# A change to a kernel

A Trainium2 kernel in raw Bass. Each change is traced through the code before it is run; then its result is given, and at the end why.

## The inputs

The reference program's inputs, by name, type and shape:

~~~text
x: float32 [50000, 128]
src: int32 [12500]
dst: int32 [12500]
edge_attr_128: float32 [12500, 128]
edge_attr_20: float32 [12500, 20]
edge_weight: float32 [12500]
L0_gnn_bn_weight: float32 [128]
L0_gnn_bn_bias: float32 [128]
L0_gnn_bn_mean: float32 [128]
L0_gnn_bn_var: float32 [128]
L0_gnn_t: float32 []
L0_gnn_W1: float32 [128, 256]
L0_gnn_b1: float32 [256]
L0_gnn_ln_weight: float32 [256]
L0_gnn_ln_bias: float32 [256]
L0_gnn_W2: float32 [256, 128]
L0_gnn_b2: float32 [128]
L1_gnn_w1: float32 [128, 128]
L1_gnn_b1: float32 [128]
L1_gnn_w2: float32 [128, 128]
L1_gnn_b2: float32 [128]
L1_gnn_gamma: float32 [128]
L1_gnn_beta: float32 [128]
L2_gnn_W_in2f: float32 [128, 128]
L2_gnn_W_f1: float32 [20, 128]
L2_gnn_b_f1: float32 [128]
L2_gnn_W_f2: float32 [128, 128]
L2_gnn_b_f2: float32 [128]
L2_gnn_W_o1: float32 [128, 128]
L2_gnn_b_o1: float32 [128]
L2_gnn_W_o2: float32 [128, 128]
L2_gnn_b_o2: float32 [128]
L3_gnn_W1l: float32 [128, 128]
L3_gnn_b1l: float32 [128]
L3_gnn_W1r: float32 [128, 128]
L3_gnn_W2l: float32 [128, 128]
L3_gnn_b2l: float32 [128]
L3_gnn_W2r: float32 [128, 128]
~~~

## The kernel

This version passes the check below. Parts that the changes do not touch are left out, as marked.

~~~python
import concourse.bass as bass
import numpy as np
from concourse import mybir
from contextlib import ExitStack
F32, BF16, I32 = mybir.dt.float32, mybir.dt.bfloat16, mybir.dt.int32
ALU, ACT, AX = mybir.AluOpType, mybir.ActivationFunctionType, mybir.AxisListType
N, E, D, RBF = 50000, 12500, 128, 20
P, R = 125, 4
G = P * R
NG, EG = N // G, E // G
SPLIT = 112
U = 4
EPS = 1e-5
NOWHERE = 100000
# ... lines 15 to 25 stand in the diff
    def __init__(self, k, c):
        self.k, self.c = k, c
        self.slot = c % U
# ... lines 29 to 36 left out
def wait(eng, sem, at, per=1, late=0, base=0):
# ... lines 38 to 64 left out
    def __init__(self, nc):
        self.nc, self.taken = nc, []
    def sem(self, name):
        self.taken.append(self.nc.alloc_semaphore(name=name))
        return self.taken[-1]
# ... lines 70 to 75 left out
def sem_list(K, name, n=U):
    return [K.sem(f"{name}{i}") for i in range(n)]
def setup(nc, K, I):
    def keep(name, shape, dt=F32):
        return K.ctx.enter_context(nc.sbuf_tensor(name, shape, dt))
    def sem(name):
        return K.sem(name)
    K.ident = keep("ident", [128, 128])
    K.eps, K.one, K.tiny = keep("eps", [128, 1]), keep("one", [128, 1]), keep("tiny", [128, 1])
    K.bn_sum, K.fold, K.bs, K.bo = keep("bn_sum", [128, 2]), keep("fold", [128, 8]), keep("bs", [128, 1]), keep("bo", [128, 1])
    K.last = keep("last", [P, EG, R])
    K.spc, K.alone = keep("spc", [128, 128]), keep("alone", [128, 128])
    K.ones3 = keep("ones3", [128, 128], BF16)
    K.ones_all = K.ones3
    K.col = {n: i for i, n in enumerate(COLS)}
    K.cols = keep("cols", [128, len(COLS)])
    K.mats = keep("mats", [128, 1920])
    K.W1c, K.W2 = K.mats[:, 0:256], K.mats[:, 256:512].rearrange("p (h n) -> p h n", h=2)
    K.wi = {n: i for i, n in enumerate(WEIGHTS)}
    K.bo2_rows = K.mats[:, 1792:1920]
    K.wf1 = keep("wf1", [RBF, 128])
    K.bias, K.bias_y, K.bias_o = keep("bias", [128, 640], BF16), keep("bias_y", [128, 512], BF16), keep("bias_o", [128, 512], BF16)
# ... lines 98 to 103 stand in the diff
                                                         ("from_", "first_", "of_h3", "to_s", "to_d", "d_slot")]
    K.c = lambda n: K.cols[:, K.col[n]:K.col[n] + 1]
    K.W = lambda n: K.mats[:, 512 + 128 * K.wi[n]:640 + 128 * K.wi[n]]
    with ExitStack() as ctx:
        def tmp(name, shape, dt=F32):
            return ctx.enter_context(nc.sbuf_tensor(name, shape, dt))
        rows_ = tmp("brows", [128, 640])
        part = [tmp(f"bpart{i}", [128, 640], BF16) for i in range(3)]
        rest = [tmp(f"brest{i}", [128, 640]) for i in range(2)]
# ... lines 113 to 115 left out
        consts, made, sq, split, wide, slots = sem("consts"), sem("made"), sem("sq"), sem("split"), sem("wide"), sem("slots")
# ... lines 117 to 156 left out
                def link(ins):
                    chain[0] += 1
                    ins.then_inc(made, 1)
                    dve.wait_ge(made, chain[0])
# ... lines 161 to 210 left out
def gather_rows(nc, pool, data, table, idx, sem, before=lambda g: None):
# ... lines 212 to 216 left out
def steps(n, stages):
    lag = max(s[0] for s in stages)
    for i in range(n + lag):
        for late, stage in stages:
            if 0 <= i - late < n:
                stage(i - late)
def past(eng, sem, t, per=1):
    if t >= 0:
        eng.wait_ge(sem, (t + 1) * per)
def past_slot(eng, sems, t, per):
    if t >= 0:
        eng.wait_ge(sems[t % len(sems)], (t // len(sems) + 1) * per)
# ... lines 229 to 240 left out
def gen_all(nc, K, out):
    ctx = ExitStack()
    def sb(n, shape, dt=F32, k=2):
        return [ctx.enter_context(nc.sbuf_tensor(f"g_{n}{i}", shape, dt)) for i in range(k)]
    def sem(n):
        return K.sem(f"g_{n}")
# ... lines 247 to 258 left out
    with ctx:
        X = sb("x", [128, G], k=NX)
        HT, SQ, Z, ZT = sb("hT", [128, G]), sb("sq", [P, R, 256]), sb("z", [P, R, 256]), sb("zT", [128, 2, G])
# ... lines 262 to 277 left out
        xsT, hn, xdT, xdc, m2, ms, lg, mx0, mx, c1, d1, d2, ex, me, den, num, lden, inv, ag, ha, same, pens = [sem(n) for n in (
            "xsT", "hn", "xdT", "xdc", "m2", "ms", "lg", "mx0", "mx", "c1", "d1", "d2", "ex", "me", "den", "num", "lden", "inv",
            "ag", "ha", "same", "pens")]
        noded, map_init, map_set, map_got = [sem(n) for n in ("noded", "map_init", "map_set", "map_got")]
        with nc.Block() as block:
# ... lines 283 to 412 left out
                def log(q):
                    past(act, red, q)
                    past(act, rs, q - 2)
                    nc.scalar.activation(LS[q % 2][:, :], SS[q % 2][:, :], ACT.Ln, bias=K.eps[0:P, :], scale=1.0 / 256).then_inc(ls, 1)
# ... lines 417 to 466 left out
            def _(dve):
# ... lines 468 to 500 left out
                def positive(q, g):
                    i = g % 2
                    past(dve, m2, g)
                    nc.vector.tensor_scalar(MS[i][:, :], MS[i][:, :], 0.0, 1e-7, ALU.max, ALU.add).then_inc(ms, 1)
# ... lines 505 to 546 left out
                def join(q, g):
# ... lines 548 to 552 left out
                nc.vector.memset(K.same[:, E:E + 1], 0.0)
                walk(seq, [(-5, "edge", maximum), (1, "all", reduce), (-4, "edge", fall), (4, "all", reduce_o), (-1, "edge", share),
# ... lines 555 to 560 stand in the diff
        seq.append(("node", t))
        if t >= 7 and t % 4 == 3:
# ... lines 563 to 567 left out
    ctx = ExitStack()
    with ctx:
        def sb(n, shape, dt=F32, k=2):
            return [ctx.enter_context(nc.sbuf_tensor(f"gin_{n}{i}", shape, dt)) for i in range(k)]
        def sem(n):
            return K.sem(f"gin_{n}")
        X, HR = sb("x", [P, 2 * R, D], k=4), sb("hr", [P, 2 * R, D], k=3)
        XE, HE, XS = sb("xe", [P, R, D]), sb("he", [P, R, D]), sb("xs", [P, R, D], k=4)
        XT, UT, SUM = sb("xT", [128, G]), sb("uT", [128, G]), sb("sum", [128, G])
# ... lines 577 to 579 left out
        now, before = sb("now", [EG, G], I32, k=1)[0], sb("before", [EG, G], I32, k=1)[0]
        place, start, run, zeros = [sb(n, [EG, G], k=1)[0] for n in ("place", "start", "run", "zeros")]
        ends, tops = sb("ends", [1, EG + 1], k=1)[0], sb("tops", [1, EG + 1], k=1)[0]
        pX, pU, pR, pS = K.ps[0:2], K.ps[2:4], K.ps[4:7], K.ps[7]
        xin, ein, got, kept, stored, stored_e = [sem_list(K, f"gin_{n}", k) for n, k in (
# ... lines 585 to 590 stand in the diff
        def out_of(q):
            kind, t = seq[q]
            return HR[t // 2 % 3][:, t % 2 * R:t % 2 * R + R, :] if kind == "node" else HE[t % 2][:, :, :]
        with nc.Block() as block:
# ... lines 595 to 617 left out
                def keep(q):
                    kind, g = seq[q]
                    if kind == "dst":
                        past_slot(sp, got, g, 16 * R)
                        move(sp, slots_of(K.xs1, g), flat(XS[g % 4]), kept[g % 4])
# ... lines 623 to 650 left out
            def _(pe):
                def turn_s(q):
                    kind, g = seq[q]
                    if kind == "dst":
                        past_slot(pe, got, g, 16 * R)
                        past(pe, scan, g - 1)
                        past(pe, made, 7)
                        for j in range(R):
                            m = nc.tensor.transpose(pS[:, P * j:P * j + P], XS[g % 4][:, j, :], K.ident[0:P, 0:P])
                        m.then_inc(sT, 1)
                def turn_x(q):
# ... lines 662 to 670 left out
                def first(q):
# ... lines 672 to 675 left out
                    row = t if kind == "node" else 0
                    other = mask[:, :] if kind == "node" else K.same[:, G * t + 1:G * t + G + 1]
                    nc.tensor.matmul(pU[q % 2][:, 0:G], neg[:, row:row + 1].to_broadcast([128, 128]), other, start=False, stop=True).then_inc(u, 1)
                def back(q):
# ... lines 680 to 685 stand in the diff
                def turn_count(n):
                    if n == 0:
                        past(pe, made, 4)
                        nc.tensor.transpose(pS[0:1, 0:EG], start[:, G - 1:G], K.ident[0:EG, 0:EG]).then_inc(turned, 1)
                    else:
                        past(pe, made, 6)
                        nc.tensor.transpose(pS[0:EG, 256:257], tops[0:1, 0:EG], K.ident[0:1, 0:1]).then_inc(turned, 1)
                past(pe, masked, 2)
# ... lines 694 to 699 stand in the diff
                        turn_s(i + 1)
# ... lines 701 to 713 left out
                def square(q):
                    past(act, hp, q)
                    past(act, acc, q - 2)
                    nc.scalar.activation(QR[q % 2][:, :], pR[q % 3][0:P, :], ACT.Square).then_inc(sq, 1)
# ... lines 718 to 728 left out
            def _(dve):
# ... lines 730 to 751 left out
                def link(ins):
                    chain[0] += 1
                    ins.then_inc(made, 1)
                    dve.wait_ge(made, chain[0])
# ... lines 756 to 781 left out
                                        N - 0.5, None, ALU.is_gt).then_inc(masked, 1)
# ... lines 783 to 788 stand in the diff
                        sums(i + 1)
# ... lines 790 to 800 left out
class Fold:
    def __init__(self, nc, K, pm, pa):
        self.nc, self.K, self.pm, self.pa = nc, K, pm, pa
        self.made, self.sq, self.e, self.ln, self.pc, self.hm = [K.sem(f"bn_{n}") for n in ("made", "sq", "e", "ln", "pc", "hm")]
        self.c = [K.fold[:, i:i + 1] for i in range(8)]
    def on_vector(self, dve):
        nc, K, c, n = self.nc, self.K, self.c, 1.0 / N
        chain = [0]
        def link(ins):
            chain[0] += 1
            ins.then_inc(self.made, 1)
            dve.wait_ge(self.made, chain[0])
# ... lines 813 to 823 left out
        link(nc.vector.tensor_scalar(c[5], K.c("bo1"), 0.0, LOG2, ALU.max, ALU.subtract))
# ... lines 825 to 829 left out
    def on_scalar(self, act):
        nc, K, c = self.nc, self.K, self.c
# ... lines 832 to 839 left out
        nc.scalar.activation(c[6], c[7], ACT.Ln, bias=K.one[:, :]).then_inc(self.ln, 1)
    def on_tensor(self, pe):
        nc, K = self.nc, self.K
# ... lines 843 to 849 stand in the diff
        self.sq_rows = ctx.enter_context(nc.sbuf_tensor(f"{name}_sq", [P, R, width], F32))
        self.s, self.l, self.r = [[ctx.enter_context(nc.sbuf_tensor(f"{name}_{n}{i}", [P, R], F32)) for i in range(2)] for n in "slr"]
        self.squared, self.summed, self.logged, self.root = [K.sem(f"{name}_{n}") for n in ("squared", "summed", "logged", "root")]
    def square(self, act, k, rows_, ready):
        past(act, ready, k)
        past(act, self.summed, k - 1)
        self.nc.scalar.activation(self.sq_rows[:, :, :].rearrange("p r d -> p (r d)"), rows_, ACT.Square).then_inc(self.squared, 1)
# ... lines 857 to 860 left out
    def reduce_of(self, dve):
        return lambda k: self.reduce(dve, k)
    def log_of(self, act):
        return lambda k: self.log(act, k)
    def log(self, act, k):
        past(act, self.summed, k)
        past(act, self.root, k - 2)
        self.nc.scalar.activation(self.l[k % 2][:, :], self.s[k % 2][:, :], ACT.Ln, bias=self.K.eps[0:P, :],
                                  scale=1.0 / self.width).then_inc(self.logged, 1)
    def exp(self, act, k, used):
        past(act, self.logged, k)
        past(act, used, k - 2)
        self.nc.scalar.activation(self.r[k % 2][:, :], self.l[k % 2][:, :], ACT.Exp, scale=-0.5).then_inc(self.root, 1)
    def times(self, k):
        return spread_cols(self.r[k % 2][:, :], self.width)
def flat(tile):
    return tile[:, :, :].rearrange("p r d -> p (r d)")
def slots_of(table, k, base=0):
    return table[base + G * k:base + G * k + G, :].rearrange("(p r) d -> p (r d)", p=P)
def banked(bank):
    return bank[0:P, :].rearrange("p (r d) -> p r d", r=R)
class Pairs:
    def __init__(self, nc, K, name, ctx):
        self.nc, self.K = nc, K
        self.sq_rows = ctx.enter_context(nc.sbuf_tensor(f"{name}_sq", [P, 2 * R, D], F32))
        self.s, self.l, self.r = [[ctx.enter_context(nc.sbuf_tensor(f"{name}_{n}{i}", [P, 2 * R], F32)) for i in range(2)] for n in "slr"]
        self.squared, self.summed, self.logged, self.root = [K.sem(f"{name}_{n}") for n in ("squared", "summed", "logged", "root")]
    def square(self, act, k, rows_, ready, per):
        past(act, ready, k, per)
        past(act, self.summed, k - 1)
        self.nc.scalar.activation(flat(self.sq_rows), rows_, ACT.Square).then_inc(self.squared, 1)
# ... lines 892 to 895 left out
    def log(self, act, k):
        past(act, self.summed, k)
        past(act, self.root, k - 2)
        self.nc.scalar.activation(self.l[k % 2][:, :], self.s[k % 2][:, :], ACT.Ln, bias=self.K.eps[0:P, :],
                                  scale=1.0 / D).then_inc(self.logged, 1)
    def exp(self, act, k, used):
        past(act, self.logged, k)
        past(act, used, k - 2)
        self.nc.scalar.activation(self.r[k % 2][:, :], self.l[k % 2][:, :], ACT.Exp, scale=-0.5).then_inc(self.root, 1)
    def times(self, k):
        return self.r[k % 2][:, :].rearrange("p (r o) -> p r o", o=1).to_broadcast([P, 2 * R, D])
# ... lines 907 to 910 left out
class Nodes:
    def __init__(self, nc, K, out, name, ctx, first, count, banks, outs=3):
        def sb(n, shape, dt=F32, k=2):
            return [ctx.enter_context(nc.sbuf_tensor(f"{name}_{n}{i}", shape, dt)) for i in range(k)]
        def sem(n):
            return K.sem(f"{name}_{n}")
        self.nc, self.K, self.table, self.begin, self.count = nc, K, out, first, count
        self.pH, self.pA, self.pX, self.pU, self.pC = banks
        self.outs = outs
        self.X, self.H, self.OUT = [sb(n, [P, 2 * R, D], k=k) for n, k in (("x", 3), ("h", 3), ("out", outs))]
        self.A, self.B = sb("a", [P, 2 * R, D]), sb("b", [P, 2 * R, D])
        self.BT, self.XT, self.HT = sb("bT", [128, G]), sb("x3T", [128, G]), sb("h3T", [128, G])
        self.na, self.nb, self.nc_ = [Pairs(nc, K, f"{name}_{n}", ctx) for n in ("na", "nb", "nc")]
        self.xin, self.stored = sem_list(K, f"{name}_xin", 3), sem_list(K, f"{name}_stored", outs)
        (self.hT, self.bt, self.back, self.a, self.x2, self.b, self.x3, self.x3T, self.xt, self.u, self.ht, self.cs, self.done) = [
            sem(n) for n in ("hT", "bt", "back", "a", "x2", "b", "x3", "x3T", "xt", "u", "ht", "cs", "done")]
        self.freed = self.done
# ... lines 928 to 966 left out
    def hidden(self, pe, k, h):
        if k < self.count:
            t = 2 * k + h
            past(pe, self.xt, t)
            past(pe, self.ht, t - 1)
            self.nc.tensor.matmul(self.pU[:, 0:G], self.K.W("W1rT"), self.XT[h][:, :], start=True, stop=True).then_inc(self.u, 1)
# ... lines 973 to 986 stand in the diff
            t = 2 * k + h
            past(act, self.hT, t)
            past(act, self.back, t - 2)
            self.nc.scalar.activation(self.BT[h][:, :], self.pH[:, 0:G], ACT.Relu, bias=self.K.bo[:, :], scale=self.K.bs[:, :]).then_inc(self.bt, 1)
    def copy_x3(self, act, k, h):
        if k < self.count:
# ... lines 993 to 1005 stand in the diff
    def log_a(self, act, k):
# ... lines 1007 to 1067 left out
    def __init__(self, nc, K, out, name, ctx, first, count, banks):
        super().__init__(nc, K, out, name, ctx, first, count, banks, 2)
        self.WAS = [ctx.enter_context(nc.sbuf_tensor(f"{name}_was{i}", [P, 2 * R, D], F32)) for i in range(1)]
        self.SET = [ctx.enter_context(nc.sbuf_tensor(f"{name}_set{i}", [P, 2 * R], I32)) for i in range(2)]
        self.win, self.isset, self.freed = sem_list(K, f"{name}_win", 1), K.sem(f"{name}_isset"), K.sem(f"{name}_freed")
# ... lines 1073 to 1105 left out
    ctx = ExitStack()
# ... lines 1107 to 1138 left out
def edges_first(nc, K, CR, rounds):
    name, last = "ef", EG - 1
    ctx = ExitStack()
    with ctx:
        def sb(n, shape, dt=F32, k=2):
            return [ctx.enter_context(nc.sbuf_tensor(f"{name}_{n}{i}", shape, dt)) for i in range(k)]
        def sem(n):
            return K.sem(f"{name}_{n}")
        X, H, HS_ = sb("x", [P, R, D], k=3), sb("h", [P, R, D], k=3), sb("hs", [P, R, D], k=4)
        F, EW, SR = sb("f", [RBF, G], k=3), sb("ew", [128, G], k=4), sb("sr", [P, G], I32, k=4)
        BT, XT, AB, SP, WT, SUM, MT = [sb(n, [128, G]) for n in ("bT", "x2T", "ab", "sp", "wT", "sum", "mT")]
        A, X2, MR, SEL = sb("a", [P, R, D]), sb("x2", [P, R, D], k=3), sb("mr", [P, R, D]), sb("sel", [P, R, G])
        RM = sb("rm", [P, R])
        SC, CNT, DL = [sb(n, [P, EG, R], k=1)[0] for n in ("sc", "cnt", "dl")]
# ... lines 1153 to 1155 left out
        na = Scaled(nc, K, f"{name}_na", ctx)
        pT, pB, pX, pH, pG, pW, pM, pC = K.ps
# ... lines 1158 to 1166 stand in the diff
            def _(pool):
# ... lines 1168 to 1204 left out
                def keep(k):
                    past(sp, x2, k)
                    move(sp, slots_of(K.x2d, last - k), flat(X2[k % 3]), kept[k % 3])
# ... lines 1208 to 1224 left out
            def _(pe):
# ... lines 1226 to 1243 left out
                def project(k):
                    past(pe, xt, k)
                    past(pe, scan, k - 1)
                    nc.tensor.matmul(pH[:, 0:G], K.W("in2f"), XT[k % 2][:, :], start=True, stop=True).then_inc(hp, 1)
# ... lines 1248 to 1254 stand in the diff
                    past(pe, wt, k - 1)
                    nc.tensor.matmul(pW[:, 0:G], K.W("f2"), SP[k % 2][:, :], start=True, stop=True).then_inc(wp, 1)
# ... lines 1257 to 1276 left out
            def _(act):
# ... lines 1278 to 1287 left out
                def size(k):
                    past(act, g1, k)
                    past(act, sp_, k - 2)
                    nc.scalar.activation(AB[k % 2][:, :], pG[:, 0:G], ACT.Abs, bias=K.c("bf1")).then_inc(ab, 1)
                def expo(k):
                    past(act, ab, k)
                    nc.scalar.activation(AB[k % 2][:, :], AB[k % 2][:, :], ACT.Exp, scale=-1.0).then_inc(e1, 1)
# ... lines 1295 to 1304 stand in the diff
                    nc.scalar.activation(flat(MR[k % 2]), pM[0:P, :], ACT.Copy).then_inc(mr, 1)
                def keep_c(k):
                    past(act, cp, k)
# ... lines 1308 to 1314 stand in the diff
                def residual(k):
                    past(dve, back, k)
# ... lines 1317 to 1329 left out
                def sums(k):
                    past(dve, hp, k)
                    past(dve, scan, k - 1)
                    past(dve, mt, k - 2)
                    c = G * (last - k)
# ... lines 1335 to 1349 stand in the diff
                    past(dve, wt, k)
                    past(dve, mT, k - 2)
                    nc.vector.tensor_tensor(MT[k % 2][:, :], WT[k % 2][:, :], SUM[k % 2][:, :], ALU.mult).then_inc(mt, 1)
# ... lines 1353 to 1409 left out
    def keep(sp, m):
        past_slot(sp, got, m, 16 * R)
        move(sp, slots_of(K.ys, m), CR[:, m % 6, :], kept[m % 6])
# ... lines 1413 to 1423 left out
    def __init__(self, K, CR, IV):
        def at(lo, n):
            return [CR[:, lo + i, :].rearrange("p (r d) -> p r d", r=R) for i in range(n)]
        self.K, self.IV = K, IV
        self.X, self.H, self.Y, self.XD, self.YD = at(6, 3), at(9, 3), at(12, 3), at(15, 3), at(18, 4)
        self.xin, self.din, self.got = K.lasting("em_xin", 3), K.lasting("em_din", 3), K.lasting("em_got", 4)
# ... lines 1430 to 1440 left out
def edges_middle(nc, K, out, ins):
    name = "em"
    ctx = ExitStack()
    with ctx:
        def sb(n, shape, dt=F32, k=2):
            return [ctx.enter_context(nc.sbuf_tensor(f"{name}_{n}{i}", shape, dt)) for i in range(k)]
        def sem(n):
            return K.sem(f"{name}_{n}")
# ... lines 1449 to 1451 left out
        BT, YT, YTD = sb("bT", [128, G]), sb("yT", [128, G]), sb("ydT", [128, G])
        A, B, BD, C = sb("a", [P, R, D]), sb("b", [P, R, D], k=3), sb("bd", [P, R, D], k=3), sb("c", [P, R, D], k=4)
        AB, SP, ABD, SPD = sb("ab", [128, G]), sb("sp", [128, G]), sb("abd", [128, G]), sb("spd", [128, G])
        XT, XTD, HT, HTD = sb("x3T", [128, G]), sb("x3dT", [128, G]), sb("hT", [128, G]), sb("hdT", [128, G])
        SUM, ME = sb("sum", [128, G]), sb("me", [128, G])
        HR, HRD = sb("hr", [P, R, D]), sb("hrd", [P, R, D])
        na, nb, nbd, nc_ = [Scaled(nc, K, f"{name}_{n}", ctx) for n in ("na", "nb", "nbd", "nc")]
# ... lines 1459 to 1469 stand in the diff
                def get(k):
# ... lines 1471 to 1515 left out
            def _(pe):
# ... lines 1517 to 1533 left out
                def turn_back(k):
                    past(pe, bt, k)
                    past(pe, a, k - 1)
                    for j in range(R):
                        m = nc.tensor.matmul(pB[0:P, D * j:D * j + D], BT[k % 2][:, P * j:P * j + P], K.cm[:, :], start=True, stop=True)
# ... lines 1539 to 1551 stand in the diff
                    past(pe, bd, k - 1)
                    nc.tensor.matmul(pO[0:P, :], K.ones3[:, 0:P], K.bias_u[:, :], start=True, stop=False)
                    for j in range(R):
                        m = nc.tensor.matmul(pO[0:P, D * j:D * j + D], SP[k % 2][:, P * j:P * j + P], K.W("o2"), start=False, stop=j == R - 1)
# ... lines 1556 to 1561 left out
                        m = nc.tensor.matmul(pO[0:P, D * j:D * j + D], SPD[k % 2][:, P * j:P * j + P], K.W("o2"), start=False, stop=j == R - 1)
# ... lines 1563 to 1578 left out
                    nc.tensor.matmul(pU[:, 0:G], K.W("W1rT"), XT[k % 2][:, :], start=True, stop=True).then_inc(u, 1)
# ... lines 1580 to 1583 left out
                    nc.tensor.matmul(pU[:, 0:G], K.W("W1rT"), XTD[k % 2][:, :], start=True, stop=False)
                    nc.tensor.matmul(pU[:, 0:G], K.W("W1lT"), ME[k % 2][:, :], start=False, stop=True).then_inc(ud, 1)
# ... lines 1586 to 1591 left out
                def back_hd(k):
                    past(pe, htd, k)
                    past(pe, hr, k)
                    for j in range(R):
                        m = nc.tensor.transpose(pH[0:P, D * j:D * j + D], HTD[k % 2][:, P * j:P * j + P], K.ident[:, :])
# ... lines 1597 to 1604 stand in the diff
                steps(EG, [(0, turn), (0, turn_y), (0, turn_back), (1, turn_x3), (0, first), (0, turn_yd), (1, hidden), (1, turn_x3d),
                           (0, first_d), (1, back_h), (1, second), (0, update), (1, hidden_d), (0, update_d), (1, back_hd)])
            @block.scalar
            def _(act):
                def relu_b(k):
# ... lines 1610 to 1627 left out
                def log(k):
                    past(act, e1, k)
                    nc.scalar.activation(AB[k % 2][:, :], AB[k % 2][:, :], ACT.Ln, bias=K.one[:, :]).then_inc(l1, 1)
# ... lines 1631 to 1634 left out
                def expo_d(k):
                    past(act, abd, k)
                    nc.scalar.activation(ABD[k % 2][:, :], ABD[k % 2][:, :], ACT.Exp, scale=-1.0).then_inc(e1d, 1)
                def log_d(k):
                    past(act, e1d, k)
# ... lines 1640 to 1648 stand in the diff
                    nc.scalar.activation(XTD[k % 2][:, :], pX[:, 0:G], ACT.Copy).then_inc(xdt, 1)
                def relu_h(k):
# ... lines 1651 to 1662 stand in the diff
                    nc.scalar.activation(flat(HR[k % 2]), pH[0:P, :], ACT.Copy).then_inc(hr, 1)
                nc.scalar.preload_act_table_set("natural_log_exp_and_others")
                steps(EG, [(0, relu_b), (1, lambda k: nbd.square(act, k, flat(BD[k % 3]), bd)), (2, lambda k: nc_.exp(act, k, done)), (0, copy_y),
# ... lines 1666 to 1672 stand in the diff
            def _(dve):
                def residual(k):
# ... lines 1675 to 1678 left out
                                                   op0=ALU.mult, op1=ALU.add).then_inc(a, 1)
# ... lines 1680 to 1708 stand in the diff
                    nc.vector.tensor_tensor(B[k % 3][:, :, :], B[k % 3][:, :, :], nb.times(k), ALU.mult).then_inc(x3, 1)
# ... lines 1710 to 1715 left out
                def apply_bd(k):
# ... lines 1717 to 1724 left out
                def average(k):
# ... lines 1726 to 1728 left out
                    nc.vector.tensor_tensor(ME[k % 2][:, :], SUM[k % 2][:, :], IV[k % 3][:, :], ALU.mult).then_inc(me, 1)
                def rows_hd(k):
# ... lines 1731 to 1746 stand in the diff
    ctx = ExitStack()
    with ctx:
        def sb(n, shape, dt=F32, k=2):
            return [ctx.enter_context(nc.sbuf_tensor(f"{name}_{n}{i}", shape, dt)) for i in range(k)]
        def sem(n):
            return K.sem(f"{name}_{n}")
        n = LateNodes(nc, K, out, "lt", ctx, NG // 2 - LATE, LATE, (K.ps[0], K.ps[1:3], K.ps[3:5], K.ps[5], K.pairs[3]))
        NH = EG - 1
        H, XD = sb("h", [P, R, D], k=NH), sb("xd", [P, R, D], k=3)
        HT, SUM, ME, IV, HTD = sb("hT", [128, G]), sb("sum", [128, G]), sb("me", [128, G]), sb("iv", [128, G], k=3), sb("hdT", [128, G], k=3)
        C = sb("c", [P, R, D], k=3)
        norm = Scaled(nc, K, f"{name}_n", ctx)
        pT, pC = K.ps[1:3], K.ps[3:5]
        got, din, sent = sem_list(K, "el_got", NH), sem_list(K, "el_din", 3), sem_list(K, "el_sent", 3)
        hT, ht, scan, me, cs, c, done = [sem(n) for n in ("hT", "ht", "scan", "me", "cs", "c", "done")]
# ... lines 1762 to 1813 left out
                        nc.tensor.matmul(pC[k % 2][0:P, D * j:D * j + D], HTD[k % 3][:, P * j:P * j + P], K.W("W2rT"), start=False, stop=False)
# ... lines 1815 to 1856 left out
    K = Kit(nc)
    K.I = I
    K.ctx = ExitStack()
    with K.ctx:
        K.pairs = [K.ctx.enter_context(nc.psum_tensor(f"banks{i}", [128, 1024], F32)) for i in range(4)]
        K.ps = [K.pairs[i // 2][:, 512 * (i % 2):512 * (i % 2) + 512] for i in range(8)]
        K.M = nc.dram_tensor("row_of", [N, 1], I32).ap()
        K.acc = nc.dram_tensor("acc", [N + G, D], F32).ap()
        K.x1 = nc.dram_tensor("x1", [N + E, D], F32).ap()
        K.h = nc.dram_tensor("h", [N + E, D], F32).ap()
        K.xs1, K.hs, K.x2d, K.ys, K.x3d = [nc.dram_tensor(n, [E, D], F32).ap() for n in
            ("x1_of_src", "h_of_src", "x2_of_dst", "y_of_src", "x3_of_dst")]
        K.h3 = nc.dram_tensor("h3", [2 * E, D], F32).ap()
        K.h3dT = nc.dram_tensor("h3_of_dst_T", [EG * 128, G], F32).ap()
        K.inv = nc.dram_tensor("inverse_count", [EG, G], F32).ap()
        setup(nc, K, I)
        K.end_phase()
        def sem(n):
            return K.sem(n)
# ... lines 1876 to 1885 left out
        ins = Inputs(K, CR, IV)
        side, keep, kept_all, ahead = sums_and_gather(K, CR, ROUNDS, sem("added"), sem_list(K, "y_got", 6), sem_list(K, "y_kept", 6), ins)
# ... lines 1888 to 1934 left out
~~~

## The check

Each version is built for the chip and then run in the instruction-level simulator with its race detector on. The run must end, and the outputs must be finite and agree with the reference within bounds. A version can fail by a data race, a semaphore race, a deadlock, NaN or inf, wrong values, a read of memory that it has not written, or a refusal by the build. The simulator fills memory that was never written with NaN and refuses most reads of bytes that still belong to an earlier tile.

## Change 1, to the kernel above

~~~diff
--- before.py
+++ after.py
@@ -15,11 +15,12 @@
 CH = G
 LATE = 10
 UNSET = 1e30
+LOG2 = float(np.log(2.0))
 VECS = [("bn_weight", "L0_gnn_bn_weight"), ("bn_bias", "L0_gnn_bn_bias"), ("bn_mean", "L0_gnn_bn_mean"),
         ("bn_var", "L0_gnn_bn_var"), ("g0", None), ("g1", None), ("c0", None), ("c1", None),
         ("L1_b1", "L1_gnn_b1"), ("L1_b2", "L1_gnn_b2"), ("gamma", "L1_gnn_gamma"),
         ("beta", "L1_gnn_beta"), ("bf1", "L2_gnn_b_f1"), ("bf2", "L2_gnn_b_f2"), ("bo1", "L2_gnn_b_o1"),
-        ("b1l", "L3_gnn_b1l"), ("t", None)]
+        ("b1l", "L3_gnn_b1l"), ("b2l", "L3_gnn_b2l"), ("t", None)]
 COLS = [n for n, _ in VECS] + ["s0", "o0", "tmp"]
 WEIGHTS = ["w1", "w2", "in2f", "f2", "o1", "o2", "W1lT", "W1rT", "W2lT", "W2rT"]
 class At:
@@ -98,6 +99,7 @@
     K.bias_s, K.bias_u = keep("bias_s", [128, 512], BF16), keep("bias_u", [128, 512], BF16)
     K.twice, K.cm = keep("twice", [128, 128]), keep("cm", [128, 128])
     K.same = keep("same", [128, E + 1], BF16)
+    K.b2c, K.b1s, K.b1d, K.bf2s, K.nbo1, K.nbf1 = [keep(n, [128, 1]) for n in ("b2c", "b1s", "b1d", "bf2s", "nbo1", "nbf1")]
     idx = keep("idx", [P, 3, EG, R], I32)
     K.src, K.dst, nxt = idx[:, 0], idx[:, 1], idx[:, 2]
     K.from_, K.first, K.of_h3, K.to_s, K.to_d, K.slot = [keep(n, [P, EG, R], I32) for n in
@@ -555,6 +557,56 @@
                            (-2, "edge", weighted), (1, "all", lambda q: scale(q, 0)), (1, "all", lambda q: scale(q, 1)), (-7, "edge", message),
                            (-1, "edge", join), (4, "all", apply), (-7, "edge", positive), (-8, "edge", runs_of), (-5, "edge", falls),
                            (-4, "edge", sums)])
+class Prepared:
+    def __init__(self, nc, K, bank, ctx):
+        self.nc, self.K, self.bank = nc, K, bank
+        self.made, self.told = K.sem("pr_made"), K.sem("pr_told")
+        self.count = 0
+        self.wide, self.row, self.rest = [ctx.enter_context(nc.sbuf_tensor(f"pr_{n}", [128, 128], F32)) for n in ("wide", "row", "rest")]
+        self.part = [ctx.enter_context(nc.sbuf_tensor(f"pr_part{i}", [128, 128], BF16)) for i in range(3)]
+    def link(self, dve, ins):
+        self.count += 1
+        ins.then_inc(self.made, 1)
+        dve.wait_ge(self.made, self.count)
+    def on_tensor(self, pe, n):
+        nc, K, bank = self.nc, self.K, self.bank
+        if n == 0:
+            pe.wait_ge(self.made, 3)
+            nc.tensor.matmul(bank[:, 320:448], self.wide[:, :], K.W("o2"), start=True, stop=True)
+            nc.tensor.matmul(bank[:, 304:305], K.W("f2"), self.rest[:, 0:1], start=True, stop=True)
+            nc.tensor.matmul(bank[:, 301:302], K.cm[:, :], K.c("b2l"), start=True, stop=True).then_inc(self.told, 1)
+        else:
+            pe.wait_ge(self.made, 8)
+            nc.tensor.matmul(bank[:, 302:303], K.W("W1rT"), K.b2c[:, :], start=True, stop=True)
+            nc.tensor.matmul(bank[:, 303:304], K.W("W1lT"), K.b2c[:, :], start=True, stop=True).then_inc(self.told, 1)
+    def on_vector(self, dve, n):
+        nc, K, bank = self.nc, self.K, self.bank
+        if n == 0:
+            self.link(dve, nc.vector.tensor_scalar(self.rest[:, 0:1], K.c("bf1"), LOG2, None, ALU.subtract))
+            self.link(dve, nc.vector.tensor_scalar(self.rest[:, 1:2], K.c("bo1"), LOG2, None, ALU.subtract))
+            self.link(dve, nc.vector.tensor_scalar(self.wide[:, :], K.ident[:, :], 0.0, self.rest[:, 1:2], ALU.mult, ALU.add))
+        elif n == 1:
+            dve.wait_ge(self.told, 1)
+            self.link(dve, nc.vector.tensor_copy(K.b2c[:, :], bank[:, 301:302]))
+            self.link(dve, nc.vector.tensor_tensor(K.bf2s[:, :], bank[:, 304:305], K.c("bf2"), ALU.add))
+            self.link(dve, nc.vector.tensor_tensor(self.row[:, :], bank[:, 320:448], K.bo2_rows[:, :], ALU.add))
+            self.link(dve, nc.vector.tensor_scalar(K.nbo1[:, :], K.c("bo1"), -1.0, None, ALU.mult))
+            self.link(dve, nc.vector.tensor_scalar(K.nbf1[:, :], K.c("bf1"), -1.0, None, ALU.mult))
+        else:
+            dve.wait_ge(self.told, 2)
+            self.link(dve, nc.vector.tensor_tensor(K.b1s[:, :], K.c("b1l"), bank[:, 302:303], ALU.subtract))
+            self.link(dve, nc.vector.tensor_tensor(K.b1d[:, :], K.c("b1l"), bank[:, 303:304], ALU.subtract))
+            self.link(dve, nc.vector.tensor_copy(self.part[0][:, :], self.row[:, :]))
+            self.link(dve, nc.vector.tensor_tensor(self.rest[:, :], self.row[:, :], self.part[0][:, :], ALU.subtract))
+            self.link(dve, nc.vector.tensor_copy(self.part[1][:, :], self.rest[:, :]))
+            self.link(dve, nc.vector.tensor_tensor(self.row[:, :], self.rest[:, :], self.part[1][:, :], ALU.subtract))
+            self.link(dve, nc.vector.tensor_copy(self.part[2][:, :], self.row[:, :]))
+            wide = K.bias_u[:, :].rearrange("p (r d) -> p r d", r=R)
+            part = [p[:, :].rearrange("p (o d) -> p o d", o=1).to_broadcast([128, R, D]) for p in self.part]
+            self.link(dve, nc.vector.tensor_scalar(wide, part[0], K.ident[:, 0:1], None, ALU.mult))
+            for i in (1, 2):
+                self.link(dve, nc.vector.scalar_tensor_tensor(out=wide, in0=part[i], scalar=K.ident[:, i:i + 1], in1=wide,
+                                                              op0=ALU.mult, op1=ALU.add))
 def gin(nc, K):
     seq = []
     for t in range(NG):
@@ -585,6 +637,7 @@
             ("xin", 4), ("ein", 2), ("got", 4), ("kept", 4), ("stored", 3), ("stored_e", 2))]
         xT, xs, sT, scan, u, ut, sq, acc, zeroed, hp, hr, masked, small_in, placed, made, turned, inv, totals = [sem(n) for n in (
             "xT", "xs", "sT", "scan", "u", "ut", "sq", "acc", "zeroed", "hp", "hr", "masked", "small_in", "placed", "made", "turned", "inv", "totals")]
+        pr = Prepared(nc, K, pR[2], ctx)
         def rows_of(q):
             kind, t = seq[q]
             return X[t // 2 % 4][:, t % 2 * R:t % 2 * R + R, :] if kind == "node" else XE[t % 2][:, :, :]
@@ -680,6 +733,8 @@
                     past(pe, ut, q)
                     past(pe, hr, q - 3)
                     past(pe, sq, q - 3)
+                    if q == 2:
+                        pe.wait_ge(pr.made, 18)
                     for j in range(R):
                         m = nc.tensor.matmul(pR[q % 3][0:P, D * j:D * j + D], UT[q % 2][:, P * j:P * j + P], K.W("w2"), start=True, stop=True)
                     m.then_inc(hp, 1)
@@ -694,6 +749,8 @@
                 for i in range(NQ + 2):
                     if i in (3, 5):
                         turn_count(i // 4)
+                    if i in (0, 2):
+                        pr.on_tensor(pe, i // 2)
                     if i < NQ:
                         turn_x(i)
                     if i + 1 < NQ:
@@ -783,6 +840,8 @@
                 for i in range(NQ + 2):
                     if i in (1, 4, 6):
                         count(i // 3)
+                    if i in (0, 1, 3):
+                        pr.on_vector(dve, (i + 1) // 2)
                     if i < NQ:
                         copy(i)
                     if i + 1 < NQ:
@@ -843,7 +902,6 @@
         nc.tensor.matmul(self.pm[:, 0:1], K.W("w2"), K.bn_sum[:, 0:1], start=True, stop=True).then_inc(self.hm, 1)
         pe.wait_ge(self.made, 12)
         nc.tensor.matmul(self.pa[:, 0:128], K.spc[:, :], K.W("o2"), start=True, stop=True).then_inc(self.pc, 1)
-LOG2 = float(np.log(2.0))
 class Scaled:
     def __init__(self, nc, K, name, ctx, width=D):
         self.nc, self.K, self.width = nc, K, width
@@ -973,14 +1031,15 @@
     def second(self, pe, k, h):
         if k < self.count:
             t, K = 2 * k + h, self.K
-            past(pe, self.ht, t)
+            past(pe, self.xt, t)
             past(pe, self.freed, k - 1)
             bank = self.pC[0:P, 512 * h:512 * h + 512]
-            self.nc.tensor.matmul(bank, K.ones3[:, 0:P], K.bias_s[:, :], start=True, stop=False)
             for j in range(R):
-                o = bank[:, D * j:D * j + D]
-                self.nc.tensor.matmul(o, self.XT[h][:, P * j:P * j + P], K.ident[:, :], start=False, stop=False)
-                m = self.nc.tensor.matmul(o, self.HT[h][:, P * j:P * j + P], K.W("W2rT"), start=False, stop=j == R - 1)
+                self.nc.tensor.matmul(bank[:, D * j:D * j + D], self.XT[h][:, P * j:P * j + P], K.ident[:, :], start=j == 0, stop=False,
+                                      is_transpose=True)
+            past(pe, self.ht, t)
+            for j in range(R):
+                m = self.nc.tensor.matmul(bank[:, D * j:D * j + D], self.HT[h][:, P * j:P * j + P], K.W("W2rT"), start=False, stop=j == R - 1)
             m.then_inc(self.cs, 1)
     def relu_b(self, act, k, h):
         if k < self.count:
@@ -993,13 +1052,13 @@
             t, bank = 2 * k + h, self.pX[h % len(self.pX)]
             past(act, self.x3T, t)
             past(act, self.cs, t - 2)
-            self.nc.scalar.activation(self.XT[h][:, :], bank[:, 0:G], ACT.Copy).then_inc(self.xt, 1)
+            self.nc.scalar.activation(self.XT[h][:, :], bank[:, 0:G], ACT.Identity, bias=self.K.b2c[:, :]).then_inc(self.xt, 1)
     def relu_h(self, act, k, h):
         if k < self.count:
             t = 2 * k + h
             past(act, self.u, t)
             past(act, self.cs, t - 2)
-            self.nc.scalar.activation(self.HT[h][:, :], self.pU[:, 0:G], ACT.Relu, bias=self.K.c("b1l")).then_inc(self.ht, 1)
+            self.nc.scalar.activation(self.HT[h][:, :], self.pU[:, 0:G], ACT.Relu, bias=self.K.b1s[:, :]).then_inc(self.ht, 1)
     def square_a(self, act, k):
         if k < self.count:
             self.na.square(act, k, flat(self.A[k % 2]), self.a, 2)
@@ -1158,9 +1217,9 @@
         bn = Fold(nc, K, pC, pM)
         xin, fin, sin, got, kept_h, kept = [sem_list(K, f"{name}_{n}", k) for n, k in (
             ("xin", 3), ("fin", 3), ("sin", 4), ("got", 4), ("kept_h", 4), ("kept", 3))]
-        (hT, bt, back, a, rm, x2, x2T, xt, hp, scan, g1, ab, e1, l1, rl, sp_, wp, wt, mt, mT, mr, sc, sel, dl, df, fi, cp, cr, tr, added,
+        (hT, bt, back, a, rm, x2, x2T, xt, hp, scan, g1, ab, e1, l1, sp_, wp, wt, mt, mT, mr, sc, sel, dl, df, fi, cp, cr, tr, added,
          rows_a, rows_b) = [sem(n) for n in (
-            "hT", "bt", "back", "a", "rm", "x2", "x2T", "xt", "hp", "scan", "g1", "ab", "e1", "l1", "rl", "sp", "wp", "wt", "mt", "mT", "mr",
+            "hT", "bt", "back", "a", "rm", "x2", "x2T", "xt", "hp", "scan", "g1", "ab", "e1", "l1", "sp", "wp", "wt", "mt", "mT", "mr",
             "sc", "sel", "dl", "df", "fi", "cp", "cr", "tr", "added", "rows_a", "rows_b")]
         with nc.Block() as block:
             @block.gpsimd
@@ -1248,7 +1307,7 @@
                 def first(k):
                     past_slot(pe, fin, k, 16)
                     past(pe, ab, k - 1)
-                    past(pe, rl, k - 1)
+                    past(pe, sp_, k - 1)
                     nc.tensor.matmul(pG[:, 0:G], K.wf1[:, :], F[k % 3][:, :], start=True, stop=True).then_inc(g1, 1)
                 def second(k):
                     past(pe, sp_, k)
@@ -1295,10 +1354,6 @@
                 def log(k):
                     past(act, e1, k)
                     nc.scalar.activation(AB[k % 2][:, :], AB[k % 2][:, :], ACT.Ln, bias=K.one[:, :]).then_inc(l1, 1)
-                def positive(k):
-                    past(act, g1, k)
-                    past(act, wp, k - 2)
-                    nc.scalar.activation(SP[k % 2][:, :], pG[:, 0:G], ACT.Relu, bias=K.c("bf1")).then_inc(rl, 1)
                 def rows_m(k):
                     past(act, mT, k)
                     past(act, cp, k - 2)
@@ -1308,7 +1363,7 @@
                     nc.scalar.activation(CR[:, last - k, :], pC[0:P, :], ACT.Copy).then_inc(cr, 1)
                 nc.scalar.preload_act_table_set("natural_log_exp_and_others")
                 bn.on_scalar(act)
-                steps(EG, [(1, na.log_of(act)), (1, lambda k: na.exp(act, k, rm)), (0, relu_b), (3, keep_c), (0, size), (0, positive),
+                steps(EG, [(1, na.log_of(act)), (1, lambda k: na.exp(act, k, rm)), (0, relu_b), (3, keep_c), (0, size),
                            (1, copy_x2), (0, expo), (2, rows_m), (0, lambda k: na.square(act, k, flat(A[k % 2]), a)), (0, log)])
             @block.vector
             def _(dve):
@@ -1335,15 +1390,15 @@
                     nc.vector.tensor_tensor_scan(SUM[k % 2][:, ::-1], K.same[:, c + 1:c + G + 1][:, ::-1], pH[:, 0:G][:, ::-1],
                                                  0.0 if k == 0 else SUM[1 - k % 2][:, 0:1], ALU.mult, ALU.add).then_inc(scan, 1)
                 def soft(k):
-                    past(dve, rl, k)
                     past(dve, l1, k)
-                    nc.vector.scalar_tensor_tensor(out=SP[k % 2][:, :], in0=SP[k % 2][:, :], scalar=LOG2, in1=AB[k % 2][:, :],
-                                                   op0=ALU.subtract, op1=ALU.add).then_inc(sp_, 1)
+                    past(dve, wp, k - 2)
+                    nc.vector.scalar_tensor_tensor(out=SP[k % 2][:, :], in0=pG[:, 0:G], scalar=K.nbf1[:, :], in1=AB[k % 2][:, :],
+                                                   op0=ALU.max, op1=ALU.add).then_inc(sp_, 1)
                 def weights(k):
                     past(dve, wp, k)
                     past_slot(dve, sin, k, 32)
                     past(dve, mt, k - 2)
-                    nc.vector.scalar_tensor_tensor(out=WT[k % 2][:, :], in0=pW[:, 0:G], scalar=K.c("bf2"), in1=EW[k % 4][:, :],
+                    nc.vector.scalar_tensor_tensor(out=WT[k % 2][:, :], in0=pW[:, 0:G], scalar=K.bf2s[:, :], in1=EW[k % 4][:, :],
                                                    op0=ALU.add, op1=ALU.mult).then_inc(wt, 1)
                 def product(k):
                     past(dve, scan, k)
@@ -1459,11 +1514,11 @@
         pT, pB, pG, pO, pX, pU, pH, pC = K.ps
         sent = sem_list(K, "em_sent", 4)
         kept_s, kept_d, kept_x, kept_t = [sem_list(K, f"em_{n}", 3) for n in ("kept_s", "kept_d", "kept_x", "kept_t")]
-        (hT, bt, yT, yt, ydT, ydt, back, a, x2, o1, ab, e1, l1, rl, sp_, o1d, abd, e1d, l1d, rld, spd, upd, b, x3, updd, bd, x3d,
-         x3T, xt, x3dT, xdt, u, ht, scan, me, ud, htd, bk, hr, bkd, hrd, cs, c, done) = [sem(n) for n in (
-            "hT", "bt", "yT", "yt", "ydT", "ydt", "back", "a", "x2", "o1", "ab", "e1", "l1", "rl", "sp", "o1d", "abd", "e1d", "l1d",
-            "rld", "spd", "upd", "b", "x3", "updd", "bd", "x3d", "x3T", "xt", "x3dT", "xdt", "u", "ht", "scan", "me", "ud", "htd",
-            "bk", "hr", "bkd", "hrd", "cs", "c", "done")]
+        (hT, bt, yT, yt, ydT, ydt, back, a, x2, o1, ab, e1, l1, sp_, o1d, abd, e1d, l1d, spd, upd, b, x3, updd, bd, x3d,
+         x3T, xt, x3dT, xdt, u, ht, scan, me, ud, htd, bk, hr, bkd, hrd, cs, done) = [sem(n) for n in (
+            "hT", "bt", "yT", "yt", "ydT", "ydt", "back", "a", "x2", "o1", "ab", "e1", "l1", "sp", "o1d", "abd", "e1d", "l1d",
+            "spd", "upd", "b", "x3", "updd", "bd", "x3d", "x3T", "xt", "x3dT", "xdt", "u", "ht", "scan", "me", "ud", "htd",
+            "bk", "hr", "bkd", "hrd", "cs", "done")]
         with nc.Block() as block:
             @block.gpsimd
             def _(pool):
@@ -1539,13 +1594,11 @@
                     m.then_inc(back, 1)
                 def first(k):
                     past(pe, yt, k)
-                    past(pe, rld, k - 1)
-                    past(pe, abd, k - 1)
+                    past(pe, spd, k - 1)
                     nc.tensor.matmul(pG[:, 0:G], K.W("o1"), YT[k % 2][:, :], start=True, stop=True).then_inc(o1, 1)
                 def first_d(k):
                     past(pe, ydt, k)
-                    past(pe, rl, k)
-                    past(pe, ab, k)
+                    past(pe, sp_, k)
                     nc.tensor.matmul(pG[:, 0:G], K.W("o1"), YTD[k % 2][:, :], start=True, stop=True).then_inc(o1d, 1)
                 def update(k):
                     past(pe, sp_, k)
@@ -1597,8 +1650,10 @@
                     m.then_inc(bkd, 1)
                 def second(k):
                     past(pe, ht, k)
-                    past(pe, c, k - 1)
-                    nc.tensor.matmul(pC[0:P, :], K.ones3[:, 0:P], K.bias_s[:, :], start=True, stop=False)
+                    past(pe, done, k - 1)
+                    for j in range(R):
+                        nc.tensor.matmul(pC[0:P, D * j:D * j + D], XT[k % 2][:, P * j:P * j + P], K.ident[:, :], start=j == 0, stop=False,
+                                         is_transpose=True)
                     for j in range(R):
                         m = nc.tensor.matmul(pC[0:P, D * j:D * j + D], HT[k % 2][:, P * j:P * j + P], K.W("W2rT"), start=False, stop=j == R - 1)
                     m.then_inc(cs, 1)
@@ -1640,9 +1695,9 @@
                     nc.scalar.activation(ABD[k % 2][:, :], ABD[k % 2][:, :], ACT.Ln, bias=K.one[:, :]).then_inc(l1d, 1)
                 def copy_x3(k):
                     past(act, x3T, k)
-                    past(act, u, k - 2)
+                    past(act, cs, k - 2)
                     past(act, scan, k - 2)
-                    nc.scalar.activation(XT[k % 2][:, :], pX[:, 0:G], ACT.Copy).then_inc(xt, 1)
+                    nc.scalar.activation(XT[k % 2][:, :], pX[:, 0:G], ACT.Identity, bias=K.b2c[:, :]).then_inc(xt, 1)
                 def copy_x3d(k):
                     past(act, x3dT, k)
                     past(act, ud, k - 2)
@@ -1651,12 +1706,12 @@
                     past(act, u, k)
                     past(act, bk, k - 2)
                     past(act, cs, k - 2)
-                    nc.scalar.activation(HT[k % 2][:, :], pU[:, 0:G], ACT.Relu, bias=K.c("b1l")).then_inc(ht, 1)
+                    nc.scalar.activation(HT[k % 2][:, :], pU[:, 0:G], ACT.Relu, bias=K.b1s[:, :]).then_inc(ht, 1)
                 def relu_hd(k):
                     past(act, ud, k)
                     past(act, bkd, k - 2)
                     past_slot(act, kept_t[0:2], k - 2, 16)
-                    nc.scalar.activation(HTD[k % 2][:, :], pU[:, 0:G], ACT.Relu, bias=K.c("b1l")).then_inc(htd, 1)
+                    nc.scalar.activation(HTD[k % 2][:, :], pU[:, 0:G], ACT.Relu, bias=K.b1d[:, :]).then_inc(htd, 1)
                 def rows_h(k):
                     past(act, bk, k)
                     past_slot(act, kept_s[0:2], k - 2, 32)
@@ -1666,7 +1721,7 @@
                            (1, nbd.log_of(act)), (1, lambda k: nbd.exp(act, k, x3d)), (1, copy_x3),
                            (0, lambda k: na.square(act, k, flat(A[k % 2]), a)), (0, size), (0, copy_yd), (0, expo), (1, relu_h), (0, log),
                            (0, size_d), (0, na.log_of(act)), (0, lambda k: na.exp(act, k, x2)), (1, copy_x3d), (0, expo_d), (0, log_d),
-                           (1, rows_h), (1, lambda k: nc_.square(act, k, flat(C[k % 4]), c)),
+                           (1, rows_h), (1, lambda k: nc_.square(act, k, pC[0:P, :], cs)),
                            (0, lambda k: nb.square(act, k, flat(B[k % 3]), b)), (1, relu_hd), (0, nb.log_of(act)),
                            (0, lambda k: nb.exp(act, k, x3)), (1, nc_.log_of(act))])
             @block.vector
@@ -1680,29 +1735,20 @@
                 def apply_a(k):
                     past(dve, na.root, k)
                     nc.vector.tensor_tensor(A[k % 2][:, :, :], A[k % 2][:, :, :], na.times(k), ALU.mult).then_inc(x2, 1)
-                def positive(k):
-                    past(dve, ab, k)
+                def soft(k):
+                    past(dve, l1, k)
                     past(dve, upd, k - 2)
-                    nc.vector.tensor_scalar(SP[k % 2][:, :], pG[:, 0:G], K.c("bo1"), 0.0, ALU.add, ALU.max).then_inc(rl, 1)
-                def soft(k):
-                    past(dve, rl, k)
-                    past(dve, l1, k)
-                    nc.vector.scalar_tensor_tensor(out=SP[k % 2][:, :], in0=SP[k % 2][:, :], scalar=LOG2, in1=AB[k % 2][:, :],
-                                                   op0=ALU.subtract, op1=ALU.add).then_inc(sp_, 1)
-                def positive_d(k):
-                    past(dve, abd, k)
+                    nc.vector.scalar_tensor_tensor(out=SP[k % 2][:, :], in0=pG[:, 0:G], scalar=K.nbo1[:, :], in1=AB[k % 2][:, :],
+                                                   op0=ALU.max, op1=ALU.add).then_inc(sp_, 1)
+                def soft_d(k):
+                    past(dve, l1d, k)
                     past(dve, updd, k - 2)
-                    nc.vector.tensor_scalar(SPD[k % 2][:, :], pG[:, 0:G], K.c("bo1"), 0.0, ALU.add, ALU.max).then_inc(rld, 1)
-                def soft_d(k):
-                    past(dve, rld, k)
-                    past(dve, l1d, k)
-                    nc.vector.scalar_tensor_tensor(out=SPD[k % 2][:, :], in0=SPD[k % 2][:, :], scalar=LOG2, in1=ABD[k % 2][:, :],
-                                                   op0=ALU.subtract, op1=ALU.add).then_inc(spd, 1)
+                    nc.vector.scalar_tensor_tensor(out=SPD[k % 2][:, :], in0=pG[:, 0:G], scalar=K.nbo1[:, :], in1=ABD[k % 2][:, :],
+                                                   op0=ALU.max, op1=ALU.add).then_inc(spd, 1)
                 def join(k):
                     past(dve, upd, k)
                     past(dve, x2, k)
                     past(dve, x3T, k - 3)
-                    past(dve, c, k - 3)
                     nc.vector.tensor_tensor(B[k % 3][:, :, :], A[k % 2][:, :, :], banked(pO), ALU.add).then_inc(b, 1)
                 def apply_b(k):
                     past(dve, nb.root, k)
@@ -1731,16 +1777,12 @@
                     past(dve, bkd, k)
                     past_slot(dve, kept_d[0:2], k - 2, 32)
                     nc.vector.tensor_copy(flat(HRD[k % 2]), pH[0:P, :]).then_inc(hrd, 1)
-                def residual_c(k):
-                    past(dve, cs, k)
-                    past(dve, x3, k)
-                    past_slot(dve, sent, k - 4, 16 * R)
-                    nc.vector.tensor_tensor(C[k % 4][:, :, :], B[k % 3][:, :, :], banked(pC), ALU.add).then_inc(c, 1)
                 def apply_c(k):
                     past(dve, nc_.root, k)
-                    nc.vector.tensor_tensor(C[k % 4][:, :, :], C[k % 4][:, :, :], nc_.times(k), ALU.mult).then_inc(done, 1)
-                steps(EG, [(1, apply_b), (1, nbd.reduce_of(dve)), (0, residual), (1, apply_bd), (1, sums), (0, positive), (1, average),
-                           (2, apply_c), (0, na.reduce_of(dve)), (0, soft), (0, positive_d), (0, apply_a), (1, residual_c), (0, join),
+                    past_slot(dve, sent, k - 4, 16 * R)
+                    nc.vector.tensor_tensor(C[k % 4][:, :, :], banked(pC), nc_.times(k), ALU.mult).then_inc(done, 1)
+                steps(EG, [(1, apply_b), (1, nbd.reduce_of(dve)), (0, residual), (1, apply_bd), (1, sums), (1, average),
+                           (2, apply_c), (0, na.reduce_of(dve)), (0, soft), (0, apply_a), (0, join),
                            (0, soft_d), (1, nc_.reduce_of(dve)), (0, nb.reduce_of(dve)), (0, join_d), (1, rows_hd)])
 def edges_last(nc, K, out):
     name = "el"
~~~

### Trace

1. Hunks in order.
   - Top: `LOG2` moved up; column `b2l` added to `VECS`.
   - `setup`: six [128,1] columns.
   - `Prepared`: uses `pR[2]` (bank 6), semaphores `pr_made` and `pr_told`, 2.3 KB of scratch; rewrites `K.bias_u`.
   - `gin`: calls to it at PE trips 0 and 2, DVE trips 0, 1 and 3, and a wait in `back(2)`.
   - `Nodes`: `second` uses transposes for the residual; `copy_x3` and `relu_h` take new biases.
   - `edges_first`: `rl` and `positive` go; `soft` reads `pG`.
   - `edges_middle`: `rl`, `rld`, `c` go; `soft`, `soft_d`, `second`, `copy_x3`, `apply_c` and the step lists change.

2. `Prepared` counts. `on_vector(0)` makes 3 links, `on_vector(1)` makes 5 (total 8), `on_vector(2)` makes 2+5+1+2 = 10 (total 18). PE waits for 3, 8 and 18, which match. PE trip 0 waits for DVE trip 0, whose call stands first in the trip. DVE trip 1 waits `told` 1, from PE trip 0. PE trip 2 waits `made` 8, from DVE trip 1. DVE trip 3, `(3+1)//2 = 2`, waits `told` 2 from PE trip 2. `back(2)` waits 18; its exact trip is left out. The loop bound `NQ + 2` fits a lag of two, trip 4. No printed wait closes a cycle.

3. Do the PSUM accesses in bank 6 collide? PE writes columns 301, 304 and 320:448; the increment sits on the last matmul, and the Trainium skill's TensorE page says matmuls complete in program order. DVE then reads all three as links 4, 5 and 6. PE's second round waits for 8, so these reads are done. DVE reads 302 and 303 after `told` 2. `back(2)`, the first printed ordinary use of `pR[2]`, waits for 18. Each start clears written bits, not data, so 320:448 survives the later small matmuls. Closed.

4. Are the scratch bytes reused too early? `rest[:, 0:1]` is read by PE before `told` 1; `rest[:, :]` is overwritten in `on_vector(2)`, after `told` 2. `row` passes through linked DVE instructions. `wide` is `ident*0 + rest[:, 1:2]`, finite. Every DVE read after a DVE write has a semaphore wait through `link`. PSUM inputs number at most one per instruction. Closed.

5. Algebra of softplus. Old SP = max(g+b,0) − LOG2 + ln. New SP = max(g,−b) + ln = old − b + LOG2. The missing term is f2ᵀ(bf1−LOG2), which `bank[:, 304:305]` holds and `bf2s` adds. For o2, `wide.T @ o2` gives (bo1−LOG2)ᵀo2 in every row; `row` adds `bo2_rows`. Three bf16 parts go to rows 0, 1, 2 of `bias_u` by columns of the identity, all others zero, and the `ones3` matmul sums them. Whether `bo2_rows` is replicated and centred like the old `bias_u` is in left-out lines; it sits in `mats` beside the weights. Nothing printed contradicts it.

6. Algebra of b2l. `XT` becomes x3 + b2c, b2c = cm·b2l. `b1s` removes W1rT's share from the hidden layer. In `hidden_d`, `ME` is the average of `XT`, so it carries b2c once where the inverse count matches the run; `b1d` removes W1lT's share. `XTD` is unchanged and needs no correction. The residual now carries b2c in place of the `bias_s` matmul. Consistent.

7. Is the transpose a legal start of an accumulation? lhsT is `XT[..]` [128,125], rhs `ident` [128,128], out [125,128] fp32, the arrangement that gives in.T. The first has `start=True`, which clears the bank's bits; j = 1..3 overwrite other columns. The Trainium skill's PSUM page states that a transpose of 1- or 2-byte elements sets no bits and never accumulates, but that an fp32 transpose does set them. Operands here are fp32, so the `W2rT` matmuls add onto the residual. Four 128-column blocks fill exactly one 2 KiB bank. Closed.

8. `Nodes.second`. XT is awaited by `past(pe, self.xt, t)`, and `past(pe, self.ht, t)` still precedes the HT matmuls. `copy_x3` waits `cs` t−2 before overwriting the same half, so the longer read is covered. `ACT.Identity` with a [128,1] bias is legal; the ScalarE page lists identity among the fillers in every set.

9. `edges_first`. `soft` waits `l1` k; ACT's `log` follows `expo`, which waits `ab`, so ACT's read of `pG` has ended: no two readers on one bank. `past(dve, wp, k - 2)` takes over the free check on `SP`. `first(k)` waits `ab` and `sp_` of k−1 before rewriting `pG`. Could the later release deadlock? `soft(k-1)` needs `log(k-1)`, which follows `first(k-1)`. The DVE and PE step lists are left out, so DVE work ahead of `soft` cannot be fully cleared; no printed wait shows a cycle.

10. `edges_middle`, trip i in the middle. PE `first(i)` needs `spd(i-1)`, from DVE trip i−1. ACT reaches `log(i)` after `relu_h(i-1)`, which needs `hidden(i-1)`; that is after `first(i)` but before `first_d(i)`. DVE `soft(i)` then runs and releases `first_d(i)`. `second(i-1)` needs `done(i-2)`, set by `apply_c(i-2)` earlier in DVE trip i, fed by `nc_.exp(i-2)` early in ACT trip i. `update(i)` feeds `join(i)`; `soft_d(i)` then feeds `update_d(i)`. `nc_.square(i-1)` needs `cs(i-1)` and comes before `nc_.reduce(i-1)`. No cycle. First trip: negative indices are skipped. The last trips drain lags 1 and 2 by the same chain.

11. Reuse in `edges_middle`. `pG`: `first_d` waits `sp_` k, which follows `l1` and so ACT's `size`; `first` waits `spd`. `pC`: ACT squares it after `cs`; DVE `nc_.reduce` reads only the squares; `apply_c` reads `pC` after `nc_.root`, hence after ACT's read; `second` waits `done` k−1. `C[k % 4]` has `past_slot(dve, sent, k - 4, 16 * R)` moved to its new only writer. `B[k % 3]` loses its `residual_c` reader, so dropping `c` is right; `x3T` k−3 guards the transpose reader. `XT`: `copy_x3` waits `cs` k−2, after both `hidden` and `second` on PE, and `scan` for DVE.

12. Removed names `rl`, `rld`, `c`: every printed wait on them is removed or replaced. Left-out lines could hold another, but nothing printed shows one. Growth in memory is about 2.3 KB in `gin` plus six columns, and the total cannot be formed.

13. No fault follows from the printed lines. The riskiest new access is the accumulation onto the transposed residual in `pC` and its later direct reads; the fp32 written-bit rule closes the sum, and `past(pe, done, k - 1)` closes the reuse. The remaining doubt lies in `bo2_rows`, the loader of the extra column, and the hidden step lists of `edges_first`. The forecast is a pass.

Verdict before the run: it passes the check (chance of passing: 77 in 100).

### Result

The version passed the check.

## Why change 1 passed

A near version failed with a data race:

~~~text
PsumBankConflict: PSUM bank conflict (core 0): DVE READ(banks3) and the earlier PE WRITE(banks3) both use PSUM bank 7, partitions 0-31, and nothing orders them: the earlier instruction is PE instruction #3599 and engine DVE is only synchronized with PE instructions through #3598.
Prior Instruction I-14643 :  PE Matmult wait:S[gin_made]>=5 out=[dt.float32@banks3_set+512:[[1024, 1], [1, 25]]] in=[dt.float32@ident_set:[[128, 25], [1, 25]], dt.float32@gin_start0_set+499:[[500, 25], [1, 1]]] start_tensor_calc=True stop_tensor_calc=True is_transpose=True tile_size=(32, 32) tile_position=(0, 0)  update:S[gin_turned]++1
[cut]
~~~

From that version to this one:

~~~diff
--- before.py
+++ after.py
@@ -577,5 +577,5 @@
             nc.tensor.matmul(bank[:, 301:302], K.cm[:, :], K.c("b2l"), start=True, stop=True).then_inc(self.told, 1)
         else:
-            pe.wait_ge(self.made, 4)
+            pe.wait_ge(self.made, 8)
             nc.tensor.matmul(bank[:, 302:303], K.W("W1rT"), K.b2c[:, :], start=True, stop=True)
             nc.tensor.matmul(bank[:, 303:304], K.W("W1lT"), K.b2c[:, :], start=True, stop=True).then_inc(self.told, 1)
@@ -638,5 +638,5 @@
         xT, xs, sT, scan, u, ut, sq, acc, zeroed, hp, hr, masked, small_in, placed, made, turned, inv, totals = [sem(n) for n in (
             "xT", "xs", "sT", "scan", "u", "ut", "sq", "acc", "zeroed", "hp", "hr", "masked", "small_in", "placed", "made", "turned", "inv", "totals")]
-        pr = Prepared(nc, K, pS, ctx)
+        pr = Prepared(nc, K, pR[2], ctx)
         def rows_of(q):
             kind, t = seq[q]
@@ -709,5 +709,4 @@
                         past(pe, scan, g - 1)
                         past(pe, made, 7)
-                        pe.wait_ge(pr.made, 18)
                         for j in range(R):
                             m = nc.tensor.transpose(pS[:, P * j:P * j + P], XS[g % 4][:, j, :], K.ident[0:P, 0:P])
@@ -735,4 +734,6 @@
                     past(pe, hr, q - 3)
                     past(pe, sq, q - 3)
+                    if q == 2:
+                        pe.wait_ge(pr.made, 18)
                     for j in range(R):
                         m = nc.tensor.matmul(pR[q % 3][0:P, D * j:D * j + D], UT[q % 2][:, P * j:P * j + P], K.W("w2"), start=True, stop=True)
@@ -749,6 +750,6 @@
                     if i in (3, 5):
                         turn_count(i // 4)
-                    if i in (2, 4):
-                        pr.on_tensor(pe, i // 4)
+                    if i in (0, 2):
+                        pr.on_tensor(pe, i // 2)
                     if i < NQ:
                         turn_x(i)
@@ -840,6 +841,6 @@
                     if i in (1, 4, 6):
                         count(i // 3)
-                    if i in (0, 3, 5):
-                        pr.on_vector(dve, (i + 1) // 3)
+                    if i in (0, 1, 3):
+                        pr.on_vector(dve, (i + 1) // 2)
                     if i < NQ:
                         copy(i)
~~~

`Prepared` shares a PSUM bank with `gin`'s own pipeline, and that is the easiest place to break. This version passes `pR[2]`, which is `K.ps[6]`. The only printed ordinary writer of it is `back(q)` with `q % 3 == 2`, first at q = 2. There `if q == 2: pe.wait_ge(pr.made, 18)` waits for all 3 + 5 + 10 vector links. Inside `Prepared`, vector reads the bank at links 4, 5 and 6, and `pe.wait_ge(self.made, 8)` holds the second matmul round behind them.

The near version passed `pS`, bank 7. The message names a PE write that waits `gin_made` >= 5 and updates `gin_turned`: `turn_count(0)`, whose transpose goes to `pS[0:1, 0:EG]`. It ran at PE trip 3, between `Prepared`'s calls at trips 2 and 4. The DVE read is not named; likely it is in `on_vector(1)` at DVE trip 3, which waits only for `told` 1 and so is not ordered with that transpose. The 18-wait in `turn_s` did not cover `turn_count`. The old `pe.wait_ge(self.made, 4)` also did not itself order links 5 and 6 before the second round (not run alone).

The rule, from the message and the Trainium skill's PSUM page: two engines on one bank and quadrant need ordering, whatever the columns.

On a chip. No chip run of this version is shown, and a pass in the simulator leaves that open.

The trace in hindsight. The forecast was right. Step 3 decided it: it put the reads at links 4, 5 and 6, found the wait of 8 behind them, and set `back(2)`'s 18 against the bank's first ordinary use. Recounted, 3 + 5 + 10 = 18 holds. Step 2's "fits a lag of two, trip 4" is a guess, since the call of `back` is left out. Steps 5, 9, 12 and 13 rest partly on left-out lines: `bo2_rows`, the column loader, the `edges_first` step lists. The pass settles these in the simulator: values agree, no deadlock, no leftover wait. Step 13 ranks the `pC` accumulation riskiest, whereas the near run broke over the bank it lent to `Prepared`, `pS`; step 3 had closed the same question for this version's `pR[2]`.

To carry over. When side work borrows a PSUM bank from a running pipeline, list every instruction of any engine that touches that bank between the first borrowed write and the last borrowed read. Check that each is ordered against the borrowed writes and reads of any other engine, even where the columns differ.
